# A change to a kernel

A Trainium2 kernel in raw Bass. Each change is traced through the code before it is run; then its result is given, and at the end why.

## The inputs

From the reference program:

~~~python
kernel_name = 'mk_prb_d1_jaxref_r4_b561d4'
_drawn_inputs = setup_inputs
def setup_inputs(seed: int=0):
    np.random.seed(seed)
    _w = jnp.asarray
    def _L0_attn_setup():
        import jax, jax.numpy as jnp
        import numpy as np
        D_MODEL = 512
        NUM_HEADS = 16
        DK = D_MODEL // NUM_HEADS
        key = jax.random.key(seed)
        kx, kq, kk, kv, ko = jax.random.split(key, 5)
        s = 1.0 / np.sqrt(D_MODEL)
        return {'x': jax.random.normal(kx, (4, 512, D_MODEL), dtype=jnp.float32), 'Wq': jax.random.normal(kq, (D_MODEL, D_MODEL), dtype=jnp.float32) * s, 'Wk': jax.random.normal(kk, (D_MODEL, D_MODEL), dtype=jnp.float32) * s, 'Wv': jax.random.normal(kv, (D_MODEL, D_MODEL), dtype=jnp.float32) * s, 'Wo': jax.random.normal(ko, (D_MODEL, D_MODEL), dtype=jnp.float32) * s}
    _L0_attn_in = _L0_attn_setup()
    def _L0_ffn_setup():
        import jax, jax.numpy as jnp
        import numpy as np
        B, S, H, I = (1, 64, 512, 1536)
        def _quantized_matmul(x, w, scale):
            wq = w.astype(jnp.float8_e4m3fn).astype(x.dtype)
            y = jnp.einsum('bsi,io->bso', x, wq)
            return y * scale
        key = jax.random.key(seed)
        ks = jax.random.split(key, 7)
        return {'x': jax.random.normal(ks[0], (B, S, H), dtype=jnp.float32), 'gate_w': jax.random.normal(ks[1], (H, I), dtype=jnp.float32) * 0.02, 'up_w': jax.random.normal(ks[2], (H, I), dtype=jnp.float32) * 0.02, 'down_w': jax.random.normal(ks[3], (I, H), dtype=jnp.float32) * 0.02, 'gate_scale': jax.random.uniform(ks[4], (I,), dtype=jnp.float32, minval=0.5, maxval=1.5), 'up_scale': jax.random.uniform(ks[5], (I,), dtype=jnp.float32, minval=0.5, maxval=1.5), 'down_scale': jax.random.uniform(ks[6], (H,), dtype=jnp.float32, minval=0.5, maxval=1.5)}
    _L0_ffn_in = _L0_ffn_setup()
    _d = {'L0_attn_x': _L0_attn_in['x'], 'L0_attn_Wq': _L0_attn_in['Wq'], 'L0_attn_Wk': _L0_attn_in['Wk'], 'L0_attn_Wv': _L0_attn_in['Wv'], 'L0_attn_Wo': _L0_attn_in['Wo'], 'L0_ffn_gate_w': _L0_ffn_in['gate_w'], 'L0_ffn_up_w': _L0_ffn_in['up_w'], 'L0_ffn_down_w': _L0_ffn_in['down_w'], 'L0_ffn_gate_scale': _L0_ffn_in['gate_scale'], 'L0_ffn_up_scale': _L0_ffn_in['up_scale'], 'L0_ffn_down_scale': _L0_ffn_in['down_scale']}
    _x0 = _d['L0_attn_x']
    _d['L0_attn_x'] = jax.random.normal(jax.random.fold_in(jax.random.key(seed), 1), (4, 1024, 512), dtype=_x0.dtype)
    del _x0
    return _d
def setup_inputs(seed=0):
    import zlib
    import numpy as np
    out = dict(_drawn_inputs(seed))
    spreads = {}
    factors = {}
    for name, (base, spread) in spreads.items():
        noise = np.random.default_rng([zlib.crc32(name.encode()), seed]).standard_normal(out[name].shape)
        drawn = base * np.exp(spread * noise) if base else spread * noise
        out[name] = jnp.asarray(drawn.astype(out[name].dtype))
    for name, factor in factors.items():
        out[name] = (out[name] * factor).astype(out[name].dtype)
    return out
~~~

## The kernel

This version passes the check below. Parts that the changes do not touch are left out, as marked.

~~~python
from contextlib import ExitStack
import concourse.bass as bass
from concourse import mybir
F32 = mybir.dt.float32
F16 = mybir.dt.float16
BF16 = mybir.dt.bfloat16
I32 = mybir.dt.int32
U32 = mybir.dt.uint32
ALU = mybir.AluOpType
ACT = mybir.ActivationFunctionType
AX = mybir.AxisListType
ds = bass.ds
P = 128
B, S, D = 4, 1024, 512
H, DK = 16, 32
INNER = 1536
KC = D // P
FC = INNER // P
NH = B * H
TILE = 512
NT = B * S // TILE
NB = TILE // P
QB = S // P
VE = 2 * DK + 2
VN = 2 * DK + 1
HI, LO = 0, 1
# ... lines 27 to 32 left out
MSCALE = 1024.0
MASKED = -3.0e38
HEADS_PER_IT = 4
NIT = NH // HEADS_PER_IT
LAG = S // (2 * P)
FT = 2 * P
# ... lines 39 to 44 left out
FF_LOADED = {(0, 11): ((0, 1), (1, 1)),
             **{(t, 5): ((2, t),) for t in range(1, NT - 1)},
# ... lines 47 to 63 stand in the diff
        for key, q0, w in pieces:
# ... lines 65 to 79 stand in the diff
DOWN_PIECES = 6
ADD_DOWN_STEP = {5: 0, 14: 1}
GATE_STEP = {4: 0, 6: 1, 8: 2, 14: 3, 16: 4, 18: 5, 19: 6, 23: 7, 25: 8, 27: 9, 31: 10, 33: 11}
# ... lines 83 to 89 stand in the diff
ADD_OUT_STEP = {23: 0, 31: 1}
def at_step(table, it, k):
# ... lines 92 to 97 stand in the diff
        eng.wait_ge(sem, value)
class Rows:
    pass
def load_head(sp, rows, n, i):
    for dst, dram, parts in ((rows.q_st[i], rows.q_dram, (HI, LO, HI)), (rows.k_st[i], rows.k_dram, (HI, HI, LO))):
        for r, w in enumerate(parts):
            sp.dma_start(dst[r * DK:(r + 1) * DK, :], dram[w, ds(n, 1)].rearrange("a d t -> (a d) t")
                         ).then_inc(rows.q_loaded[i], 16)
def load_v(sp, rows, n, i):
    sp.dma_start(rows.v_sb[i][:, :, :], rows.v_dram[ds(n, 1)].rearrange("a p k e -> p (a k) e")
# ... lines 108 to 114 stand in the diff
        blk, k0, w = M_UNITS[u]
        wait(pe, rows.m_red, NM * m + u + 1 - len(banks))
        nc.tensor.matmul(banks[u % len(banks)][:, 0:w], rows.q_st[i][part, blk * P:(blk + 1) * P],
                         rows.k_st[i][part, k0:k0 + w], start=True, stop=True).then_inc(rows.m_mm, 1)
def row_maxima(nc, dve, rows, banks, m, par, units):
    mx = rows.mx[par]
    for u in units:
        i, k0, w = M_UNITS[u]
        if u == 0 and m > 1:
            dve.wait_ge(rows.m_hi, m - 1)
            dve.wait_ge(rows.m_lo, m - 1)
        if len(banks) > 2:
            wait(dve, rows.m_red, NM * m + u - 1)
        src = banks[u % len(banks)][:, 0:w]
        at = mx[:, i:i + 1]
        if k0 + w == (i + 1) * P:
            if k0:
                dve.wait_ge(rows.m_red, NM * m + M_UNITS.index((i, 0, 512)) + 1)
            dve.wait_ge(rows.m_mm, NM * m + u + 1)
            ins = nc.vector.tensor_tensor_reduce(
                out=rows.junk[u % 2][:, 0:w], in0=src, in1=rows.mask[:, 512 - w:512], scale=1.0,
                scalar=at if k0 else MASKED, op0=ALU.add, op1=ALU.max, accum_out=at)
        else:
            dve.wait_ge(rows.m_mm, NM * m + u + 1)
            ins = nc.vector.tensor_reduce(at, src, AX.X, ALU.max)
        ins.then_inc(rows.m_red, 1)
# ... lines 141 to 164 stand in the diff
    GC = INNER // 2
# ... lines 166 to 169 left out
    with ExitStack() as ctx:
        def sb(name, shape, dt):
            return ctx.enter_context(nc.sbuf_tensor(name, shape, dt))
        def sem(name):
            return ctx.enter_context(nc.semaphore(name))
# ... lines 175 to 433 left out
        def _(dve):
# ... lines 435 to 557 left out
            def feed_forward_factors():
# ... lines 559 to 570 left out
                nc.vector.tensor_scalar(half_gs[:, :], gs[:, :], 0.5, None, ALU.mult)
                nc.vector.scalar_tensor_tensor(c_ff[:, :], gs[:, :], bound[:, 3:4], us[:, :], ALU.mult, ALU.mult)
# ... lines 573 to 578 stand in the diff
                          6: ("magnitude 0",), 7: ("add 0",), 8: ("off 0", "magnitude 1"), 9: ("add 1",), 11: ("off 1",)}
# ... lines 580 to 638 left out
        def _(pe):
# ... lines 640 to 710 left out
            pe.wait_ge(rows.m_red, 2 * NM)
            pe.wait_ge(ffspread, 1)
# ... lines 713 to 721 stand in the diff
        def sb(name, shape, dt):
            return ctx.enter_context(nc.sbuf_tensor(name, shape, dt))
        def sem(name):
            return ctx.enter_context(nc.semaphore(name))
        rows.q_st.append(sb("q_st3", [3 * DK + 2, S], F16))
        rows.k_st.append(sb("k_st3", [3 * DK + 2, S], F16))
        for i in (2, 3):
# ... lines 729 to 735 stand in the diff
        a_part = sb("a_part", [P, 2, D], F16)
        a_t = sb("a_t", [P, 2, KC, P], F16)
# ... lines 738 to 744 stand in the diff
        o_sb = [sb(f"o_sb{i}", [P, D], F32) for i in range(2)]
# ... lines 746 to 751 stand in the diff
        xb_loaded = sem("xb_loaded")
        out_stored = [sem(f"out_stored{i}") for i in range(2)]
        ones_set = sem("ones_set2")
        e_mm = sem("e_mm")
        exp_done = sem("exp_done")
        diag_done = sem("diag_done")
# ... lines 758 to 763 stand in the diff
# ... lines 764 to 766 left out
        fu_done = sem("fu_done")
        fuse_hi = sem("fuse_hi")
        fuse_lo = sem("fuse_lo")
# ... lines 770 to 777 left out
# ... lines 778 to 794 stand in the diff
# ... lines 795 to 800 left out
        def _(sp):
            def load_tile(t):
                sp.dma_start(xt[:, :, :, :].rearrange("p w k t -> p (w k) t"),
                             xn_dram[ds(t, 1)].rearrange("a p w k t -> p (a w k) t")).then_inc(xt_loaded, 16)
# ... lines 805 to 829 stand in the diff
# ... lines 830 to 835 left out
            for r in range(NIT - LAG, NIT):
                for i in range(2):
# ... lines 838 to 852 stand in the diff
                pool.wait_ge(xb_loaded, 16 * (t + 1))
                nc.gpsimd.tensor_tensor(at, ff_out[:, :], at, ALU.add).then_inc(res_done, 1)
# ... lines 855 to 892 stand in the diff
                for i in range(2):
# ... lines 894 to 953 stand in the diff
                    wait(act, turn_mm, late(i, r) - 1)
                    nc.scalar.copy(late_part[i][:, HI, :], attention_rows(i, r)).then_inc(split_link, 1)
        @block.vector
        def _(dve):
            def normalise(n, half):
                batch, head = n // H, n % H
# ... lines 960 to 987 left out
            def swiglu(f, t):
                g = FC * t + f
                dve.wait_ge(tanh_done, g + 1)
                wait(dve, fu_done, g)
# ... lines 992 to 1023 stand in the diff
            for half in range(2):
                normalise(NH - 1, half)
# ... lines 1026 to 1038 left out
        def _(pe):
# ... lines 1040 to 1061 stand in the diff
                    pe.wait_ge(v_loaded[s], 16 * uses)
                pe.wait_ge(p_lo_dve, len(DVE_LOW) * n + low_parts(DVE_LOW, units - 1))
                pe.wait_ge(p_lo_pool, len(POOL_LOW) * n + low_parts(POOL_LOW, units - 1))
            def feed_forward(h, f, it):
# ... lines 1066 to 1069 left out
                for part in (HI, LO):
                    for kc in range(KC):
                        mm = nc.tensor.matmul(ff_bank[f % 2][:, h * FT:(h + 1) * FT],
                                              (wg8, wu8)[h][:, kc, f * P:(f + 1) * P], xt[:, part, kc, :],
                                              start=(part == HI and kc == 0), stop=(part == LO and kc == KC - 1))
                if h == 1:
                    mm.then_inc(ff_mm, 1)
# ... lines 1077 to 1083 stand in the diff
                                              start=(f == 0 and part == HI), stop=(f == FC - 1 and part == LO))
                if piece == DOWN_PIECES - 1:
                    mm.then_inc(down_mm, 1)
# ... lines 1087 to 1094 left out
            def project(i, piece, r, out=misc, src=a_t):
                products = [(ap, wp, kc) for ap, wp in TERMS for kc in range(KC)]
                for m, (ap, wp, kc) in list(enumerate(products))[piece * 4:piece * 4 + 4]:
                    mm = nc.tensor.matmul(out[:, :], src[:, ap, kc, :], wo_t[:, wp, kc, :],
                                          start=(m == 0), stop=(m == len(products) - 1))
                if piece == PROJ_PIECES - 1:
                    mm.then_inc(op_mm, 1)
            def iteration(it, with_out):
                first = it == 0
# ... lines 1104 to 1125 stand in the diff
                                pe.wait_ge(o_ready, 2 * r + s - 1)
                            else:
                                pe.wait_ge(mt_copied, n + 1)
# ... lines 1129 to 1144 left out
            over_iterations(iteration)
# ... lines 1146 to 1156 stand in the diff
            for piece in range(DOWN_PIECES):
                down(1, piece, NIT - 1)
# ... lines 1159 to 1166 left out
            def last_iteration(r, more):
                last_turn(1, r)
                last_project(0, r)
# ... lines 1170 to 1176 stand in the diff
def build(nc, x, wq, wk, wv, wo, gate_w, up_w, down_w, gate_s, up_s, down_s, out):
    q_dram = nc.dram_tensor("q_parts", (2, NH, DK, S), F16, kind="Internal").ap()
    k_dram = nc.dram_tensor("k_parts", (2, NH, DK, S), F16, kind="Internal").ap()
    v_dram = nc.dram_tensor("v_parts", (NH, P, QB, VE), F16, kind="Internal").ap()
    xn_dram = nc.dram_tensor("xn_parts", (NIT, P, 2, KC, FT), F16, kind="Internal").ap()
    with ExitStack() as ctx:
        def sb(name, shape, dt):
# ... lines 1184 to 1193 stand in the diff
        rows = Rows()
        rows.q_dram, rows.k_dram, rows.v_dram = q_dram, k_dram, v_dram
        rows.q_st = [sb(f"q_st{i}", [3 * DK + 2, S], F16) for i in range(3)]
        rows.k_st = [sb(f"k_st{i}", [3 * DK + 2, S], F16) for i in range(3)]
# ... lines 1198 to 1207 stand in the diff
        rows.m_mm = sem("m_mm")
        rows.m_red = sem("m_red")
        rows.m_hi = sem("m_hi")
        rows.m_lo = sem("m_lo")
        rows.m_neg_set = sem("m_neg_set")
# ... lines 1213 to 1219 stand in the diff
    import numpy as _np
# ... lines 1221 to 1225 left out
    for name in _INS:
        a = _np.ascontiguousarray(inputs[name])
        arrays[f"in_{name}"] = a
        args.append(nc.dram_tensor(f"in_{name}", a.shape, _mybir.dt.from_np(a.dtype), kind="ExternalInput").ap())
    args.append(nc.dram_tensor("out_0", (B, S, D), F32, kind="ExternalOutput").ap())
# ... lines 1231 to 1233 left out
~~~

## The check

Each version is built for the chip and then run in the instruction-level simulator with its race detector on. The run must end, and the outputs must be finite and agree with the reference within bounds. A version can fail by a data race, a semaphore race, a deadlock, NaN or inf, wrong values, a read of memory that it has not written, or a refusal by the build. The simulator fills memory that was never written with NaN and refuses most reads of bytes that still belong to an earlier tile.

## Change 1, to the kernel above

~~~diff
--- before.py
+++ after.py
@@ -47,17 +47,20 @@
              **{(t, 7): ((0, t + 1),) for t in range(1, NT - 1)},
              **{(t, 11): ((1, t + 1),) for t in range(1, NT - 1)}, (NT - 1, 3): ((2, NT - 1),)}
 HEADS_LOADED = {(2, 3): 0, (2, 6): 1, (3, 3): 2}
-EARLY_MAXIMA = ({c: (2 * (c - 3), 2 * (c - 3) + 1) for c in range(3, 9)},
-                {c: (2 * (c - 2), 2 * (c - 2) + 1) for c in range(2, 8)})
-M_UNITS = ([(i, 0, (i + 1) * P) for i in range(4)]
-           + [(i, k0, (i + 1) * P - 512 if k0 else 512)
-              for i, k0 in ((4, 0), (5, 0), (4, 512), (6, 0), (5, 512), (7, 0), (6, 512), (7, 512))])
-E_UNITS = [[(0, 0, 512)], [(1, 128, 384), (3, 384, 128)], [(2, 256, 256), (6, 768, 256)],
-           [(0, 512, 512)], [(1, 512, 512)], [(2, 512, 512)], [(3, 512, 512)],
-           [(4, 512, 512)], [(5, 640, 384), (7, 896, 128)]]
+EARLY_MAXIMA = ({c: (2 * (c - 3), 2 * (c - 3) + 1) for c in range(3, 7)},
+                {c: (2 * (c - 2), 2 * (c - 2) + 1) for c in range(2, 6)})
+MB = 6
+MQ = MB * P
+ROWS = (6, 7)
+M_UNITS = ([(i, 0, (i + 1) * P) for i in range(4)] + [(4, 0, 512), (5, 0, 512), (4, 512, P), (5, 512, 2 * P)])
+E_UNITS = [[(0, 0, 512)], [(1, 128, 384), (3, 384, 128)], [(2, 256, 256), (4, 512, 256)],
+           [(0, 512, 256), (1, 512, 256)], [(2, 512, 256), (3, 512, 256)], [(5, 640, 128)]]
 NM, NE = len(M_UNITS), len(E_UNITS)
-DIAGONAL = {0: 0, 1: 384, 2: 256, 7: 0, 8: 384}
+UNIT_WIDTH = [sum(w for _, _, w in pieces) for pieces in E_UNITS]
+DIAGONAL = {0: 0, 1: 384, 2: 256, 5: 0}
 ND = len(DIAGONAL)
+PT_AT = [2 * P * sum(i + 1 for i in ROWS[:r]) for r in range(len(ROWS))]
+PT_SIZE = 2 * P * sum(i + 1 for i in ROWS)
 def p_column(j, i):
     for u, pieces in enumerate(E_UNITS):
         at = u * 512
@@ -65,15 +68,26 @@
             if key == j and q0 <= i * P < q0 + w:
                 return at + i * P - q0
             at += w
-POOL_LOW = (1, 2, 3, 4, 5, 6, 7)
+U = 9
+STEPS = HEADS_PER_IT * U
+POOL_LOW = (1, 2, 4)
 DVE_LOW = tuple(u for u in range(NE) if u not in POOL_LOW)
-RING = 6
-FU = 3
-STEPS = HEADS_PER_IT * NE
+RING = 5
+FU = 2
+FP = FC // 2
+E_STEP = {0: 0, 1: 1, 2: 2, 6: 3, 7: 4, 8: 5}
+HIGH_STEP = {1: 0, 2: 1, 3: 2, 7: 3, 8: 4, 9: 5}
+LOW_STEP = {2: 0, 3: 1, 4: 2, 8: 3, 9: 4, 10: 5}
+ROW_SCORES_STEP = {0: 0, 3: 1}
+ROW_MAX_STEP = {0: 0, 3: 1}
+ROW_EXP_STEP = {2: 0, 5: 1}
+ROW_HIGH_STEP = {3: 0, 5: 1}
+ROW_LOW_STEP = {4: 0, 6: 1}
 def low_parts(units, k):
     return len(units) * (k // NE) + sum(u <= k % NE for u in units)
-M_STEP = {1: (0, 1), 2: (2,), 3: (3,), 4: (4,), 5: (5, 6), 6: (7, 8), 7: (9, 10), 8: (11,)}
-PV_STEP = {1: (0, 1), 2: (2,), 3: (3,), 5: (4,), 6: (5,), 7: (6,), 8: (7,)}
+M_STEP = {3: (0, 1), 4: (2,), 5: (3, 4), 6: (5,), 7: (6, 7)}
+PV_STEP = {1: (0, 1), 2: (2,), 3: (3,), 5: (7,), 6: (6,), 7: (5,), 8: (4,)}
+FIRST_ROW, LAST_ROW = (0, 7), (3, 4)
 ROW_STEP = {6: 0, 15: 1, 24: 2, 32: 3}
 DOWN_STEP = {0: [(0, 0), (0, 1)], 1: [(0, 2)], 2: [(0, 3)], 3: [(0, 4)], 4: [(0, 5)],
              9: [(1, 0), (1, 1)], 10: [(1, 2)], 11: [(1, 3)], 12: [(1, 4)], 13: [(1, 5)]}
@@ -83,7 +97,7 @@
 UP_STEP = {5: 0, 7: 1, 13: 2, 15: 3, 17: 4, 18: 5, 22: 6, 24: 7, 26: 8, 27: 9, 31: 10, 34: 11}
 TANH_STEP = {k + 1: f for k, f in UP_STEP.items()}
 SWIGLU_STEP = {k + 2: f for k, f in UP_STEP.items()}
-FUSE_STEP = {**{k + 3: f for k, f in UP_STEP.items() if f > 1}, 14: 0, 15: 1}
+FUSE_STEP = {**{k + 3: f // 2 for k, f in UP_STEP.items() if f > 1 and f % 2 == 1}, 15: 0}
 SPLIT_STEP = {12: 0, 20: 1}
 PROJ_STEP = {20: [(0, 0)], 21: [(0, 1)], 22: [(0, 2)], 28: [(1, 0)], 29: [(1, 1)], 30: [(1, 2)]}
 PROJ_PIECES = 3
@@ -92,6 +106,11 @@
     found = [(table[k], it)] if k in table else []
     if k + STEPS in table and it > 0:
         found.append((table[k + STEPS], it - 1))
+    return found
+def of_head(table, n, u):
+    found = [(table[u], n)] if u in table else []
+    if u + U in table and n > 0:
+        found.append((table[u + U], n - 1))
     return found
 def wait(eng, sem, value):
     if value > 0:
@@ -108,7 +127,7 @@
                  ).then_inc(rows.v_loaded[i], 16)
 def store_row(sp, rows, i, m):
     sp.wait_ge(rows.mt_copied, m)
-    sp.dma_start(rows.q_st[i][3 * DK:3 * DK + 2, :], rows.m_row[i % 2][:, :]).then_inc(rows.row_loaded[i], 16)
+    sp.dma_start(rows.q_st[i][3 * DK:3 * DK + 2, 0:MQ], rows.m_row[i % 2][:, :]).then_inc(rows.row_loaded[i], 16)
 def maxima_scores(nc, pe, rows, banks, m, i, units):
     part = slice(0, 3 * DK)
     for u in units:
@@ -141,24 +160,24 @@
 def high_maxima(nc, act, rows, m, par):
     act.wait_ge(rows.m_red, NM * (m + 1))
     wait(act, rows.mt_mm, m)
-    nc.scalar.mul(rows.m_part[:, 0:8], rows.mx[par][:, :], -1.0 / MSCALE).then_inc(rows.m_hi, 1)
+    nc.scalar.mul(rows.m_part[:, 0:MB], rows.mx[par][:, :], -1.0 / MSCALE).then_inc(rows.m_hi, 1)
 def low_maxima(nc, pool, rows, m, par):
     pool.wait_ge(rows.m_red, NM * (m + 1))
     nc.gpsimd.tensor_scalar(rows.m_neg[:, :], rows.mx[par][:, :], -1.0 / MSCALE, None, ALU.mult).then_inc(rows.m_neg_set, 1)
     pool.wait_ge(rows.m_neg_set, m + 1)
     pool.wait_ge(rows.m_hi, m + 1)
-    nc.gpsimd.tensor_tensor(rows.m_part[:, 8:16], rows.m_neg[:, :], rows.m_part[:, 0:8],
+    nc.gpsimd.tensor_tensor(rows.m_part[:, MB:2 * MB], rows.m_neg[:, :], rows.m_part[:, 0:MB],
                             ALU.subtract).then_inc(rows.m_lo, 1)
 def turn_maxima(nc, pe, rows, misc, ident, m):
     pe.wait_ge(rows.m_lo, m + 1)
-    nc.tensor.transpose(misc[0:16, 0:P // 2].bitcast(F16), rows.m_part[:, :], ident[:, :]).then_inc(rows.mt_mm, 1)
+    nc.tensor.transpose(misc[0:2 * MB, 0:P // 2].bitcast(F16), rows.m_part[:, :], ident[:, :]).then_inc(rows.mt_mm, 1)
 def copy_row(nc, dve, rows, misc, m, i, last_use):
     dve.wait_ge(rows.mt_mm, m + 1)
     wait(dve, rows.row_loaded[(i + 2) % 4], 16 * last_use)
-    nc.vector.tensor_copy(rows.m_row[i % 2][:, :], misc[0:16, 0:P // 2].bitcast(F16)).then_inc(rows.mt_copied, 1)
+    nc.vector.tensor_copy(rows.m_row[i % 2][:, :], misc[0:2 * MB, 0:P // 2].bitcast(F16)).then_inc(rows.mt_copied, 1)
 def prepare(nc, x, weights, ffn, scales, xn_dram, keep, rows, bank):
-    wo_t, wg8, wu8, wd8, ident, s_exp, c_out, half_gs, c_ff, ds_row = (
-        keep[n] for n in ("wo_t", "wg8", "wu8", "wd8", "ident", "s_exp", "c_out", "half_gs", "c_ff", "ds_row"))
+    wo_t, wg8, wu8, wd8, ident, s_exp, s_neg, c_out, half_gs, c_ff, ds_row = (
+        keep[n] for n in ("wo_t", "wg8", "wu8", "wd8", "ident", "s_exp", "s_neg", "c_out", "half_gs", "c_ff", "ds_row"))
     gate_w, up_w, down_w = ffn
     q_dram, k_dram, v_dram = rows.q_dram, rows.k_dram, rows.v_dram
     x_v = x.rearrange("b (u k p) d -> (b u) p k d", k=NB, p=P)
@@ -573,6 +592,7 @@
                 step(nc.vector.tensor_scalar(ds_row[:, :], ds_row[:, :], bound[:, 2:3], None, ALU.mult), 16)
             def factors_of_weights():
                 step(nc.vector.tensor_tensor(s_exp[:, :], w_pow[:, 0:1], w_pow[:, 1:2], ALU.mult), 1)
+                nc.vector.tensor_scalar(s_neg[:, :], s_exp[:, :], -(float(DK) ** -0.5), None, ALU.mult)
                 step(nc.vector.tensor_scalar(s_exp[:, :], s_exp[:, :], float(DK) ** -0.5, None, ALU.mult), 2)
                 step(nc.vector.tensor_tensor(c_out[:, :], w_pow[:, 2:3], w_pow[:, 3:4], ALU.mult), 3)
             first_tile = {0: ("max 2",), 1: ("power 2",), 2: ("statistics",), 3: ("low 2",), 4: ("normalise",),
@@ -713,9 +733,9 @@
             nc.tensor.matmul(bank[0][:, :], ones[:, :], spread[:, :, :].rearrange("p n q -> p (n q)"), start=True,
                              stop=True).then_inc(ffmax_mm, 1)
             pe.wait_ge(k_ones_set, 3)
-def attend(nc, x, out, xn_dram, keep, rows, bank):
-    wo_t, wg8, wu8, wd8, ident, s_exp, c_out, half_gs, c_ff, ds_row = (
-        keep[n] for n in ("wo_t", "wg8", "wu8", "wd8", "ident", "s_exp", "c_out", "half_gs", "c_ff", "ds_row"))
+def attend(nc, x, out, xn_dram, keep, rows, pair, bank):
+    wo_t, wg8, wu8, wd8, ident, s_exp, s_neg, c_out, half_gs, c_ff, ds_row = (
+        keep[n] for n in ("wo_t", "wg8", "wu8", "wd8", "ident", "s_exp", "s_neg", "c_out", "half_gs", "c_ff", "ds_row"))
     x_v = x.rearrange("b (i p) d -> (b i) p d", p=P)
     out_v = out.rearrange("b (i p) d -> (b i) p d", p=P)
     with ExitStack() as ctx:
@@ -729,7 +749,13 @@
             rows.v_sb.append(sb(f"v_sb{i}", [P, QB, VE], F16))
         q_st, k_st, v_sb = rows.q_st, rows.k_st, rows.v_sb
         p32 = [sb(f"p32_{i}", [P, 512], F32) for i in range(RING)]
-        probs = [sb(f"probs{i}", [P, 2, NE * 512], F16) for i in range(2)]
+        probs = [sb(f"probs{i}", [P, 2, sum(UNIT_WIDTH)], F16) for i in range(2)]
+        row32 = [sb(f"row32_{i}", [P, (ROWS[i] + 1) * P], F32) for i in range(2)]
+        row16 = [sb(f"row16_{i}", [P, 2 * (ROWS[i] + 1) * P], F16) for i in range(2)]
+        p_t = sb("p_t", [P, PT_SIZE], F16)
+        row_bias = sb("row_bias", [P, 2], F32)
+        mask_bf = sb("mask_bf", [P, P], mybir.dt.bfloat16)
+        ident_bf = sb("ident_bf", [P, P], mybir.dt.bfloat16)
         rsum = sb("rsum", [P, QB // 2], F32)
         o_low = sb("o_low", [P, QB // 2, DK], F32)
         attn = sb("attn", [P, 2, QB, D], F32)
@@ -738,7 +764,7 @@
         xt = sb("xt", [P, 2, KC, FT], F16)
         th = [sb(f"th{i}", [P, FT], F32) for i in range(2)]
         ga = sb("ga", [P, FT], F32)
-        fu = [sb(f"fu{i}", [P, FT], F32) for i in range(FU)]
+        fu = [sb(f"fu{i}", [P, 2 * FT], F32) for i in range(FU)]
         fuse = sb("fuse", [P, 2, FC, FT], F16)
         ff_out = sb("ff_out", [P, D], F32)
         res = keep["res"]
@@ -746,6 +772,8 @@
         st_bank, m_bank = bank[0:2], bank[2:4]
         o_bank, ff_bank, misc = bank[4], bank[5:7], bank[7]
         o_half = o_bank[:, 0:QB // 2 * VN].rearrange("p (i e) -> p i e", e=VN)
+        row_top = o_bank[:, QB // 2 * VN:QB // 2 * VN + 2]
+        row_bank = (pair[1], pair[0])
         o_sum = o_bank[:, 512 - QB // 2 * DK:512].rearrange("p (i d) -> p i d", d=DK)
         q_loaded, v_loaded, row_loaded, mt_copied = rows.q_loaded, rows.v_loaded, rows.row_loaded, rows.mt_copied
         xt_loaded = sem("xt_loaded")
@@ -758,6 +786,15 @@
         p_hi = sem("p_hi")
         p_lo_dve = sem("p_lo_dve")
         p_lo_pool = sem("p_lo_pool")
+        bf_set = sem("bf_set")
+        row_mm = sem("row_mm")
+        row_red = sem("row_red")
+        row_bias_set = sem("row_bias_set")
+        row_exp = sem("row_exp")
+        row_hi = sem("row_hi")
+        row_lo = sem("row_lo")
+        row_used = sem("row_used")
+        row_turned = [sem(f"row_turned{i}") for i in range(2)]
         pv_mm = sem("pv_mm")
         o_link = sem("o_link")
         o_done = sem("o_done")
@@ -778,17 +815,20 @@
         op_mm = sem("op_mm")
         o_ready = sem("o_ready")
         block = ctx.enter_context(nc.Block())
+        def fuse_pair(part, p):
+            return fuse[:, part, 2 * p:2 * p + 2, :].rearrange("p f t -> p (f t)")
         def over_iterations(step):
             for it in range(NIT):
                 step(it, it >= LAG)
-        def take_low(eng, ops, units, it, k, signal):
-            if k % NE not in units or (it == 0 and k < 0):
+        def take_low(eng, ops, units, u, n, signal):
+            if u not in units:
                 return
-            s, u = k // NE, k % NE
-            at = slice(u * 512, (u + 1) * 512)
-            eng.wait_ge(p_hi, STEPS * it + k + 1)
-            ops.tensor_tensor(probs[s % 2][:, LO, at], p32[k % RING][:, :], probs[s % 2][:, HI, at],
+            e, at = NE * n + u, slice(u * 512, u * 512 + UNIT_WIDTH[u])
+            eng.wait_ge(p_hi, e + 1)
+            ops.tensor_tensor(probs[n % 2][:, LO, at], p32[e % RING][:, 0:UNIT_WIDTH[u]], probs[n % 2][:, HI, at],
                               ALU.subtract).then_inc(signal, 1)
+        def row_width(r):
+            return (ROWS[r] + 1) * P
         late_part = [probs[0][:, HI, i * 2 * D:(i + 1) * 2 * D].rearrange("p (w d) -> p w d", w=2)
                      for i in range(2)]
         late_t = [probs[0][:, LO, i * 2 * D:(i + 1) * 2 * D].rearrange("p (w k t) -> p w k t", w=2, k=KC)
@@ -805,25 +845,36 @@
             for i in range(2):
                 sp.sem_inc(out_stored[i], 16)
             load_tile(0)
+            def turn_row(n, r):
+                sp.wait_ge(row_lo, 2 * n + r + 1)
+                wait(sp, row_used, 2 * n - r)
+                w = 2 * row_width(r)
+                sp.dma_start_transpose(p_t[:, PT_AT[r]:PT_AT[r] + w].rearrange("p (b t) -> p b t", t=P),
+                                       row16[r][:, :]).then_inc(row_turned[r], 16)
             def iteration(it, with_out):
                 for s in range(HEADS_PER_IT):
                     n = 4 * it + s
-                    wait(sp, e_mm, NE * n)
-                    load_head(sp, rows, (n + 3) % NH, (s + 3) % 4)
-                    wait(sp, pv_mm, 2 * (n - 1))
-                    load_v(sp, rows, (n + 2) % NH, (s + 2) % 4)
+                    if n + 3 < NH:
+                        wait(sp, e_mm, NE * n)
+                        load_head(sp, rows, n + 3, (s + 3) % 4)
+                    if n + 2 < NH:
+                        wait(sp, pv_mm, 2 * (n - 1))
+                        load_v(sp, rows, n + 2, (s + 2) % 4)
                     if with_out and s in (2, 3):
                         store_out(2 * (it - LAG) + s - 2, s - 2, it - LAG)
                     if s == 3:
                         sp.wait_ge(keep["v_stored"], 16 * NT)
                         sp.dma_start(res[:, ds(it % 4 * 2, 2), :],
                                      x_v[ds(2 * it, 2)].rearrange("a p d -> p a d")).then_inc(xb_loaded, 16)
-                    store_row(sp, rows, (s + 1) % 4, n + 2)
+                    if n + 1 < NH:
+                        store_row(sp, rows, (s + 1) % 4, n + 2)
                     if with_out and s in (1, 2):
                         turn_attention(s - 1, it - LAG)
-                    if s == 3:
+                    for r in range(2):
+                        turn_row(n, r)
+                    if s == 3 and it < NIT - 1:
                         sp.wait_ge(ff_mm, FC * (it + 1))
-                        load_tile((it + 1) % NIT)
+                        load_tile(it + 1)
             def turn_attention(i, r):
                 sp.wait_ge(split_done, 2 * r + i + 1)
                 wait(sp, op_mm, 2 * r + i)
@@ -838,15 +889,18 @@
                     store_out(2 * r + i, i, r)
             for i in range(2):
                 sp.wait_ge(out_stored[i], 16 * (NIT + 1))
-                sp.wait_ge(row_loaded[i], 16 * (NIT + (i == 0)))
+                sp.wait_ge(row_turned[i], 16 * NH)
             for i in range(4):
-                sp.wait_ge(q_loaded[i], 96 * (NIT + (i < 3)))
-                sp.wait_ge(v_loaded[i], 16 * (NIT + (i < 2)))
-            sp.wait_ge(xt_loaded, 16 * (NIT + 1))
+                sp.wait_ge(q_loaded[i], 96 * NIT)
+                sp.wait_ge(v_loaded[i], 16 * NIT)
+                sp.wait_ge(row_loaded[i], 16 * NIT)
+            sp.wait_ge(xt_loaded, 16 * NIT)
             sp.wait_ge(turned, 16 * 2 * (NIT - LAG))
         @block.gpsimd
         def _(pool):
             pool.sem_inc(res_done, 1)
+            nc.gpsimd.tensor_copy(mask_bf[:, :], rows.mask[:, 512 - P:512]).then_inc(bf_set, 1)
+            nc.gpsimd.tensor_copy(ident_bf[:, :], ident[:, :]).then_inc(bf_set, 1)
             def add_down(i, t):
                 at = res[:, ds(t % 4 * 2 + i, 1), :].rearrange("p a d -> p (a d)")
                 pool.wait_ge(dn_link, 2 * t + i + 1)
@@ -855,38 +909,50 @@
             def low_of_attention(i, r, part, rows):
                 pool.wait_ge(split_link, 2 * r + i + 1)
                 nc.gpsimd.tensor_tensor(part[:, LO, :], rows, part[:, HI, :], ALU.subtract).then_inc(split_done, 1)
-            def low_of_fuse(f, t):
-                pool.wait_ge(fuse_hi, FC * t + f + 1)
-                nc.gpsimd.tensor_tensor(fuse[:, LO, f, :], fu[f % FU][:, :], fuse[:, HI, f, :],
+            def low_of_fuse(p, t):
+                pool.wait_ge(fuse_hi, FP * t + p + 1)
+                nc.gpsimd.tensor_tensor(fuse_pair(LO, p), fu[p % FU][:, :], fuse_pair(HI, p),
                                         ALU.subtract).then_inc(fuse_lo, 1)
+            def select(u, n):
+                if u not in DIAGONAL:
+                    return
+                pool.wait_ge(exp_done, NE * n + u + 1)
+                blocks = 2 if DIAGONAL[u] else 1
+                step = DIAGONAL[u] or P
+                at = p32[(NE * n + u) % RING][:, :].rearrange("p (b q) -> p b q", q=P)
+                at = at[:, 0:(blocks - 1) * (step // P) + 1:step // P, :]
+                nc.gpsimd.affine_select(out=at, in_=at, compare_op=ALU.is_ge, fill=0.0, base=0,
+                                        pattern=[[0, blocks], [1, P]], channel_multiplier=-1).then_inc(diag_done, 1)
+            def low_of_row(r, n):
+                pool.wait_ge(row_hi, 2 * n + r + 1)
+                w = row_width(r)
+                nc.gpsimd.tensor_tensor(row16[r][:, w:2 * w], row32[r][:, :], row16[r][:, 0:w],
+                                        ALU.subtract).then_inc(row_lo, 1)
             def iteration(it, with_out):
                 for s in range(HEADS_PER_IT):
-                    for u in range(NE):
-                        if u in DIAGONAL:
-                            pool.wait_ge(exp_done, NE * (4 * it + s) + u + 1)
-                            blocks = 2 if DIAGONAL[u] else 1
-                            step = DIAGONAL[u] or P
-                            at = p32[(s * NE + u) % RING][:, :].rearrange("p (b q) -> p b q", q=P)
-                            at = at[:, 0:(blocks - 1) * (step // P) + 1:step // P, :]
-                            nc.gpsimd.affine_select(out=at, in_=at, compare_op=ALU.is_ge, fill=0.0, base=0,
-                                                    pattern=[[0, blocks], [1, P]], channel_multiplier=-1
-                                                    ).then_inc(diag_done, 1)
-                        take_low(pool, nc.gpsimd, POOL_LOW, it, s * NE + u - 2, p_lo_pool)
-                        if u == 2:
-                            low_maxima(nc, pool, rows, 4 * it + s + 1, (s + 1) % 2)
-                        for f, ti in at_step(FUSE_STEP, it, s * NE + u):
-                            low_of_fuse(f, ti)
-                        if s * NE + u in ADD_DOWN_STEP and it > 0:
-                            add_down(ADD_DOWN_STEP[s * NE + u], it - 1)
-                        if with_out and s * NE + u - 1 in SPLIT_STEP:
-                            i, r = SPLIT_STEP[s * NE + u - 1], it - LAG
+                    n = 4 * it + s
+                    for u in range(U):
+                        k = s * U + u
+                        if u in E_STEP:
+                            select(E_STEP[u], n)
+                        for unit, head in of_head(LOW_STEP, n, u):
+                            take_low(pool, nc.gpsimd, POOL_LOW, unit, head, p_lo_pool)
+                        if u in ROW_LOW_STEP:
+                            low_of_row(ROW_LOW_STEP[u], n)
+                        if u == 2 and n + 1 < NH:
+                            low_maxima(nc, pool, rows, n + 1, (s + 1) % 2)
+                        for p, ti in at_step(FUSE_STEP, it, k):
+                            low_of_fuse(p, ti)
+                        if k in ADD_DOWN_STEP and it > 0:
+                            add_down(ADD_DOWN_STEP[k], it - 1)
+                        if with_out and k - 1 in SPLIT_STEP:
+                            i, r = SPLIT_STEP[k - 1], it - LAG
                             low_of_attention(i, r, a_part, attention_rows(i, r))
             over_iterations(iteration)
-            for k in (STEPS - 2, STEPS - 1):
-                take_low(pool, nc.gpsimd, POOL_LOW, NIT - 1, k, p_lo_pool)
+            take_low(pool, nc.gpsimd, POOL_LOW, 4, NH - 1, p_lo_pool)
             for k in range(STEPS, STEPS + 3):
-                for f, t in at_step(FUSE_STEP, NIT - 1, k):
-                    low_of_fuse(f, t)
+                for p, t in at_step(FUSE_STEP, NIT - 1, k):
+                    low_of_fuse(p, t)
             for i in range(2):
                 add_down(i, NIT - 1)
             for r in range(NIT - LAG, NIT):
@@ -894,60 +960,73 @@
                     low_of_attention(i, r, late_part[i], attention_rows(i, r))
         @block.scalar
         def _(act):
-            def take_high(it, k):
-                if it == 0 and k < 0:
-                    return
-                s, u = k // NE, k % NE
-                act.wait_ge(exp_done, STEPS * it + k + 1)
+            def take_high(u, n):
+                e, w = NE * n + u, UNIT_WIDTH[u]
+                act.wait_ge(exp_done, e + 1)
                 if u in DIAGONAL:
-                    act.wait_ge(diag_done, ND * (HEADS_PER_IT * it + s) + sorted(DIAGONAL).index(u) + 1)
+                    act.wait_ge(diag_done, ND * n + sorted(DIAGONAL).index(u) + 1)
                 if u == 0:
-                    wait(act, pv_mm, 2 * (HEADS_PER_IT * it + s - 1))
-                nc.scalar.copy(probs[s % 2][:, HI, u * 512:(u + 1) * 512], p32[k % RING][:, :]).then_inc(p_hi, 1)
+                    wait(act, pv_mm, 2 * (n - 1))
+                nc.scalar.copy(probs[n % 2][:, HI, u * 512:u * 512 + w], p32[e % RING][:, 0:w]).then_inc(p_hi, 1)
+            def exponentials(u, n):
+                e, w = NE * n + u, UNIT_WIDTH[u]
+                act.wait_ge(e_mm, e + 1)
+                old = e - RING
+                wait(act, p_lo_pool, low_parts(POOL_LOW, old))
+                wait(act, p_lo_dve, low_parts(DVE_LOW, old))
+                nc.scalar.activation(p32[e % RING][:, 0:w], st_bank[u % 2][:, 0:w],
+                                     ACT.Exp, scale=s_exp[:, :]).then_inc(exp_done, 1)
+            def exponentials_of_row(r, n):
+                act.wait_ge(row_bias_set, 2 * n + r + 1)
+                wait(act, row_lo, 2 * (n - 1) + r + 1)
+                nc.scalar.activation(row32[r][:, :], row_bank[r][:, 0:row_width(r)], ACT.Exp,
+                                     bias=row_bias[:, r:r + 1], scale=s_exp[:, :]).then_inc(row_exp, 1)
+            def high_of_row(r, n):
+                act.wait_ge(row_exp, 2 * n + r + 1)
+                wait(act, row_turned[r], 16 * n)
+                nc.scalar.copy(row16[r][:, 0:row_width(r)], row32[r][:, :]).then_inc(row_hi, 1)
             def tanh_of_gate(f, t):
                 g = FC * t + f
                 act.wait_ge(ff_mm, g + 1)
                 wait(act, ga_done, g - 1)
                 nc.scalar.activation(th[f % 2][:, :], ff_bank[f % 2][:, 0:FT], ACT.Tanh,
                                      scale=half_gs[:, f:f + 1]).then_inc(tanh_done, 1)
-            def high_of_fuse(f, t):
-                act.wait_ge(fu_done, FC * t + f + 1)
-                if f == 0:
+            def high_of_fuse(p, t):
+                act.wait_ge(fu_done, FC * t + 2 * p + 2)
+                if p == 0:
                     wait(act, down_mm, 2 * t)
-                nc.scalar.copy(fuse[:, HI, f, :], fu[f % FU][:, :]).then_inc(fuse_hi, 1)
+                nc.scalar.copy(fuse_pair(HI, p), fu[p % FU][:, :]).then_inc(fuse_hi, 1)
             def iteration(it, with_out):
                 for s in range(HEADS_PER_IT):
                     n = HEADS_PER_IT * it + s
-                    for u in range(NE):
-                        k = s * NE + u
-                        e = NE * n + u
-                        act.wait_ge(e_mm, e + 1)
-                        old = k - RING
-                        if old % NE in POOL_LOW:
-                            wait(act, p_lo_pool, HEADS_PER_IT * len(POOL_LOW) * it + low_parts(POOL_LOW, old))
-                        else:
-                            wait(act, p_lo_dve, HEADS_PER_IT * len(DVE_LOW) * it + low_parts(DVE_LOW, old))
-                        nc.scalar.activation(p32[k % RING][:, :], st_bank[(s + u) % 2][:, :],
-                                             ACT.Exp, scale=s_exp[:, :]).then_inc(exp_done, 1)
-                        take_high(it, k - 1)
-                        if u == 1:
+                    for u in range(U):
+                        k = s * U + u
+                        if u in E_STEP:
+                            exponentials(E_STEP[u], n)
+                        for unit, head in of_head(HIGH_STEP, n, u):
+                            take_high(unit, head)
+                        if u in ROW_EXP_STEP:
+                            exponentials_of_row(ROW_EXP_STEP[u], n)
+                        if u in ROW_HIGH_STEP:
+                            high_of_row(ROW_HIGH_STEP[u], n)
+                        if u == 1 and n + 1 < NH:
                             high_maxima(nc, act, rows, n + 1, (s + 1) % 2)
                         for f, t in at_step(TANH_STEP, it, k):
                             tanh_of_gate(f, t)
-                        for f, t in at_step(FUSE_STEP, it, k):
-                            high_of_fuse(f, t)
+                        for p, t in at_step(FUSE_STEP, it, k):
+                            high_of_fuse(p, t)
                         if with_out and k in SPLIT_STEP:
                             i, r = SPLIT_STEP[k], it - LAG
                             act.wait_ge(o_done, 2 * HEADS_PER_IT * it)
                             wait(act, turned, 16 * (2 * r + i))
                             nc.scalar.copy(a_part[:, HI, :], attention_rows(i, r)).then_inc(split_link, 1)
             over_iterations(iteration)
-            take_high(NIT - 1, STEPS - 1)
+            take_high(NE - 1, NH - 1)
             for k in range(STEPS, STEPS + 3):
                 for f, t in at_step(TANH_STEP, NIT - 1, k):
                     tanh_of_gate(f, t)
-                for f, t in at_step(FUSE_STEP, NIT - 1, k):
-                    high_of_fuse(f, t)
+                for p, t in at_step(FUSE_STEP, NIT - 1, k):
+                    high_of_fuse(p, t)
             act.wait_ge(o_done, 2 * NH)
             for r in range(NIT - LAG, NIT):
                 for i in range(2):
@@ -992,32 +1071,44 @@
                 nc.vector.scalar_tensor_tensor(ga[:, :], th[f % 2][:, :], 1.0, ff_bank[f % 2][:, 0:FT],
                                                ALU.add, ALU.mult).then_inc(ga_done, 1)
                 dve.wait_ge(ga_done, g + 1)
-                wait(dve, fuse_lo, g - FU + 1)
-                nc.vector.scalar_tensor_tensor(fu[f % FU][:, :], ff_bank[f % 2][:, FT:2 * FT], c_ff[:, f:f + 1],
+                if f % 2 == 0:
+                    wait(dve, fuse_lo, g // 2 - FU + 1)
+                at = fu[f // 2 % FU][:, f % 2 * FT:(f % 2 + 1) * FT]
+                nc.vector.scalar_tensor_tensor(at, ff_bank[f % 2][:, FT:2 * FT], c_ff[:, f:f + 1],
                                                ga[:, :], ALU.mult, ALU.mult).then_inc(fu_done, 1)
+            def maximum_of_row(r, n):
+                dve.wait_ge(row_mm, 2 * n + r + 1)
+                nc.vector.tensor_reduce(row_top[:, r:r + 1], row_bank[r][:, 0:row_width(r)], AX.X, ALU.max
+                                        ).then_inc(row_red, 1)
+                dve.wait_ge(row_red, 2 * n + r + 1)
+                nc.vector.tensor_scalar(row_bias[:, r:r + 1], row_top[:, r:r + 1], s_neg[:, 0:1], None, ALU.mult
+                                        ).then_inc(row_bias_set, 1)
             nc.vector.memset(k_st[3][3 * DK:3 * DK + 2, :], MSCALE).then_inc(ones_set, 1)
             def iteration(it, with_out):
                 for s in range(HEADS_PER_IT):
                     n = 4 * it + s
-                    for u in range(NE):
-                        k = s * NE + u
+                    for u in range(U):
+                        k = s * U + u
                         if u == 4 and n > 0:
                             normalise(n - 1, 0)
                         for f, t in at_step(SWIGLU_STEP, it, k):
                             swiglu(f, t)
-                        row_maxima(nc, dve, rows, m_bank, n + 2, s % 2, M_STEP.get(u, ()))
-                        take_low(dve, nc.vector, DVE_LOW, it, k - 2, p_lo_dve)
-                        if k in ROW_STEP:
+                        if u in ROW_MAX_STEP:
+                            maximum_of_row(ROW_MAX_STEP[u], n)
+                        if n + 2 < NH:
+                            row_maxima(nc, dve, rows, m_bank, n + 2, s % 2, M_STEP.get(u, ()))
+                        for unit, head in of_head(LOW_STEP, n, u):
+                            take_low(dve, nc.vector, DVE_LOW, unit, head, p_lo_dve)
+                        if k in ROW_STEP and n + 1 < NH:
                             copy_row(nc, dve, rows, misc, n + 1, (s + 1) % 4, it if s == 0 else it + 1)
-                        if u == NE - 1 and n > 0:
+                        if u == U - 1 and n > 0:
                             normalise(n - 1, 1)
                         if with_out and k in ADD_OUT_STEP:
                             add_output(ADD_OUT_STEP[k], it - LAG)
                         if k in ADD_DOWN_STEP and it > 0:
                             scale_down(ADD_DOWN_STEP[k], it - 1)
             over_iterations(iteration)
-            for k in (STEPS - 2, STEPS - 1):
-                take_low(dve, nc.vector, DVE_LOW, NIT - 1, k, p_lo_dve)
+            take_low(dve, nc.vector, DVE_LOW, NE - 1, NH - 1, p_lo_dve)
             for k in range(STEPS, STEPS + 3):
                 for f, t in at_step(SWIGLU_STEP, NIT - 1, k):
                     swiglu(f, t)
@@ -1040,22 +1131,46 @@
             def scores(n, s, u):
                 e = NE * n + u
                 wait(pe, exp_done, e - 1)
+                if u == 3:
+                    pe.wait_ge(row_exp, 2 * n + 2)
                 at = 0
                 for j, q0, w in E_UNITS[u]:
-                    mm = nc.tensor.matmul(st_bank[(s + u) % 2][:, at:at + w], k_st[s][:, j * P:(j + 1) * P],
+                    mm = nc.tensor.matmul(st_bank[u % 2][:, at:at + w], k_st[s][:, j * P:(j + 1) * P],
                                           q_st[s][:, q0:q0 + w], start=True, stop=True)
                     at += w
                 mm.then_inc(e_mm, 1)
+            def scores_of_row(n, s, r):
+                if r == 0:
+                    pe.wait_ge(rows.m_red, NM * min(n + 2, NH))
+                else:
+                    pe.wait_ge(exp_done, NE * n + 3)
+                part, i, w = slice(0, 3 * DK), ROWS[r], row_width(r)
+                for at, size in ((0, 512), (512, w - 512)):
+                    nc.tensor.matmul(row_bank[r][:, at:at + size], q_st[s][part, i * P:(i + 1) * P],
+                                     k_st[s][part, at:at + size], start=True, stop=at == 0)
+                if n == r == 0:
+                    pe.wait_ge(bf_set, 2)
+                nc.tensor.matmul(row_bank[r][:, w - P:w], ident_bf[:, :], mask_bf[:, :], start=False,
+                                 stop=True).then_inc(row_mm, 1)
+            def probabilities(n, i, j, part):
+                if i in ROWS:
+                    at = PT_AT[ROWS.index(i)] + part * (i + 1) * P + j * P
+                    return p_t[:, at:at + P]
+                at = p_column(j, i)
+                return probs[n % 2][:, part, at:at + P]
             def values(n, s, i):
-                if i % (QB // 2) == 0:
+                if i in FIRST_ROW:
                     wait(pe, o_done, 2 * n + i // (QB // 2))
+                if i in ROWS:
+                    pe.wait_ge(row_turned[ROWS.index(i)], 16 * (n + 1))
                 for j in range(i + 1):
-                    at = p_column(j, i)
                     for part in (HI, LO):
-                        mm = nc.tensor.matmul(o_half[:, i % (QB // 2), :], probs[s % 2][:, part, at:at + P],
+                        mm = nc.tensor.matmul(o_half[:, i % (QB // 2), :], probabilities(n, i, j, part),
                                               v_sb[s][:, j, 0:VN], start=(j == 0 and part == HI),
                                               stop=(j == i and part == LO))
-                if i % (QB // 2) == QB // 2 - 1:
+                if i in ROWS:
+                    mm.then_inc(row_used, 1)
+                if i in LAST_ROW:
                     mm.then_inc(pv_mm, 1)
             def start_values(n, s, uses, units):
                 if units < NE:
@@ -1077,7 +1192,7 @@
             def down(i, piece, t):
                 units = range(piece * FC // DOWN_PIECES, (piece + 1) * FC // DOWN_PIECES)
                 if i == 0:
-                    pe.wait_ge(fuse_lo, FC * t + units[-1] + 1)
+                    pe.wait_ge(fuse_lo, FP * t + units[-1] // 2 + 1)
                 for f in units:
                     for part in (HI, LO):
                         mm = nc.tensor.matmul(misc[:, :], fuse[:, part, f, i * P:(i + 1) * P], wd8[:, f, :],
@@ -1104,22 +1219,28 @@
                 r = it - LAG
                 for s in range(HEADS_PER_IT):
                     n = 4 * it + s
-                    for u in range(NE):
-                        k = s * NE + u
+                    for u in range(U):
+                        k = s * U + u
                         if u == 0:
                             pe.wait_ge(row_loaded[s], 16 * (it + 1))
                         if s == 3 and u == 0 and first:
                             pe.wait_ge(ones_set, 1)
-                        scores(n, s, u)
-                        if u == 1:
-                            pe.wait_ge(q_loaded[(s + 2) % 4], 96 * ((it + 1) if s < 2 else (it + 2)))
-                        maxima_scores(nc, pe, rows, m_bank, n + 2, (s + 2) % 4, M_STEP.get(u, ()))
+                        if u in E_STEP:
+                            scores(n, s, E_STEP[u])
+                        if u in ROW_SCORES_STEP:
+                            scores_of_row(n, s, ROW_SCORES_STEP[u])
+                        if n + 2 < NH:
+                            units = M_STEP.get(u, ())
+                            if 0 in units:
+                                pe.wait_ge(q_loaded[(s + 2) % 4], 96 * ((it + 1) if s < 2 else (it + 2)))
+                                pe.wait_ge(row_exp, 2 * n + 1)
+                            maxima_scores(nc, pe, rows, m_bank, n + 2, (s + 2) % 4, units)
                         if n > 0:
                             if u in (1, 5):
                                 start_values(n - 1, (s + 3) % 4, it if s == 0 else it + 1, 3 if u == 1 else NE)
                             for i in PV_STEP.get(u, ()):
                                 values(n - 1, (s + 3) % 4, i)
-                        if k in ROW_STEP:
+                        if k in ROW_STEP and n + 1 < NH:
                             if s in (0, 1) and not first:
                                 pe.wait_ge(dn_link, 2 * it - 1 + s)
                             elif s in (2, 3) and with_out:
@@ -1146,11 +1267,11 @@
             start_values(NH - 1, 3, NIT, 3)
             for i in range(3):
                 values(NH - 1, 3, i)
-            pe.wait_ge(mt_copied, NH + 1)
+            pe.wait_ge(o_ready, 2 * (NIT - LAG))
             for piece in range(DOWN_PIECES - 1):
                 down(0, piece, NIT - 1)
             start_values(NH - 1, 3, NIT, NE)
-            for i in range(3, QB):
+            for i in (3, 7, 6, 5, 4):
                 values(NH - 1, 3, i)
             down(0, DOWN_PIECES - 1, NIT - 1)
             pe.wait_ge(dn_link, 2 * NIT - 1)
@@ -1170,7 +1291,7 @@
                 if more:
                     last_turn(0, r + 1)
                 last_project(1, r)
-            pe.wait_ge(rows.m_red, NM * (NH + 2))
+            pe.wait_ge(row_exp, 2 * NH)
             last_turn(0, NIT - LAG)
             for r in range(NIT - LAG, NIT):
                 last_iteration(r, r < NIT - 1)
@@ -1184,10 +1305,13 @@
             return ctx.enter_context(nc.sbuf_tensor(name, shape, dt))
         def sem(name):
             return ctx.enter_context(nc.semaphore(name))
-        bank = [ctx.enter_context(nc.psum_tensor(f"bank{i}", [P, 512], F32)) for i in range(8)]
+        pair = [ctx.enter_context(nc.psum_tensor(f"pair{i}", [P, 2 * 512], F32)) for i in range(2)]
+        bank = [pair[i // 2][:, i % 2 * 512:(i % 2 + 1) * 512] for i in range(4)]
+        bank += [ctx.enter_context(nc.psum_tensor(f"bank{i}", [P, 512], F32)) for i in range(4, 8)]
         keep = {"wo_t": sb("wo_t", [P, 2, KC, D], F16), "wg8": sb("wg8", [P, KC, INNER], F16),
                 "wu8": sb("wu8", [P, KC, INNER], F16), "wd8": sb("wd8", [P, FC, D], F16),
                 "ident": sb("ident", [P, P], F16), "s_exp": sb("s_exp", [P, 1], F32),
+                "s_neg": sb("s_neg", [P, 1], F32),
                 "c_out": sb("c_out", [P, 1], F32), "half_gs": sb("half_gs", [P, FC], F32),
                 "c_ff": sb("c_ff", [P, FC], F32), "ds_row": sb("ds_row", [P, D], F32),
                 "res": sb("res", [P, QB, D], F32), "v_stored": sem("v_stored")}
@@ -1198,10 +1322,10 @@
         rows.v_sb = [sb(f"v_sb{i}", [P, QB, VE], F16) for i in range(2)]
         rows.mask = sb("mask", [P, 512], F32)
         rows.junk = [sb(f"junk{i}", [P, 512], mybir.dt.bfloat16) for i in range(2)]
-        rows.mx = [sb(f"mx{i}", [P, 8], F32) for i in range(2)]
-        rows.m_neg = sb("m_neg", [P, 8], F32)
-        rows.m_part = sb("m_part", [P, 16], F16)
-        rows.m_row = [sb(f"m_row{i}", [16, P], F16) for i in range(2)]
+        rows.mx = [sb(f"mx{i}", [P, MB], F32) for i in range(2)]
+        rows.m_neg = sb("m_neg", [P, MB], F32)
+        rows.m_part = sb("m_part", [P, 2 * MB], F16)
+        rows.m_row = [sb(f"m_row{i}", [2 * MB, P], F16) for i in range(2)]
         rows.q_loaded = [sem(f"q_loaded{i}") for i in range(4)]
         rows.v_loaded = [sem(f"v_loaded{i}") for i in range(4)]
         rows.row_loaded = [sem(f"row_loaded{i}") for i in range(4)]
@@ -1213,7 +1337,7 @@
         rows.mt_mm = sem("mt_mm")
         rows.mt_copied = sem("mt_copied")
         prepare(nc, x, (wq, wk, wv, wo), (gate_w, up_w, down_w), (gate_s, up_s, down_s), xn_dram, keep, rows, bank)
-        attend(nc, x, out, xn_dram, keep, rows, bank)
+        attend(nc, x, out, xn_dram, keep, rows, pair, bank)
 _INS = ["L0_attn_x", "L0_attn_Wq", "L0_attn_Wk", "L0_attn_Wv", "L0_attn_Wo", "L0_ffn_gate_w", "L0_ffn_up_w",
         "L0_ffn_down_w", "L0_ffn_gate_scale", "L0_ffn_up_scale", "L0_ffn_down_scale"]
 def kernel(**inputs):
~~~

### Trace

1. Hunks in order.
- Constants: `NM` 12→8, `NE` 9→6, `MB=6`, `ROWS=(6,7)`, `UNIT_WIDTH`=[512,512,512,512,512,128], `PT_AT`=[0,1792], `PT_SIZE`=3840.
- Step tables: `U=9`, `RING=5`, `FU=2`, `FP=6`, new `M_STEP`, `PV_STEP`, `ROW_*_STEP`.
- `FUSE_STEP` counts pairs; `of_head` added.
- `store_row`, the maxima helpers and `copy_row` shrink to 6 blocks (`0:MQ`, `2*MB`).
- `factors_of_weights`: new write of `s_neg`.
- `attend`: new `row32`, `row16`, `p_t`, `row_bias`, `mask_bf`, `ident_bf`; `fu` doubled; `row_top` in `o_bank`; `row_bank=(pair[1], pair[0])`; new semaphores `bf_set`, `row_*`.
- `take_low` indexed by `e`.
- SP: `turn_row`, wrap-around loads removed, final counts.
- Pool: bf16 copies, `select`, `low_of_row`, paired `low_of_fuse`.
- ACT: `exponentials`, `exponentials_of_row`, `high_of_row`.
- DVE: `swiglu` into `fu` halves, `maximum_of_row`.
- PE: `scores_of_row`, `probabilities`, `values` order and increments, `down` wait, tail waits.
- `build`: banks 0–3 become two pairs; `s_neg`; smaller `mx`, `m_*`.

2. `factors_of_weights`. Three consecutive DVE instructions:
- A: `step(tensor_tensor(s_exp, w_pow.., mult), 1)` writes `s_exp`.
- B: `tensor_scalar(s_neg, s_exp, ...)` reads `s_exp`, with no `step`, no increment, no wait.
- C: `step(tensor_scalar(s_exp, s_exp, ...), 2)` overwrites `s_exp`.

The body of `step` is left out. Its use shows that the kernel orders A before C by a count. Suppose `step` waits after A. Then B's read of A's result is ordered. B still signals nothing, and no wait names B before C writes `s_exp`. C follows B only by queue position. Suppose instead `step` waits before its own instruction. Then B reads `s_exp` with no wait on A. The Trainium skill, "VectorE: DVE Perf Modes", states that the drain between DVE ops is no visibility fence and that a read straight after a same-engine write was seen stale. For write after read on one engine the Trainium skill does not say. The kernel itself guards such pairs: `swiglu` has `wait(dve, fu_done, g)` before rewriting `ga`, which the same engine read. On either reading, one pair on `s_exp` has no semaphore between its accesses. This runs once, in `prepare`, on every schedule.

3. `row_top` is columns 260–261 of `o_bank` (4·65=260). `o_half` is columns 0–259 of the same bank, on all 128 partitions. DVE `maximum_of_row(r, n)` writes and reads `row_top` with `dve.wait_ge(row_mm, 2*n+r+1)` as its only wait on PE. Take n=1, r=0. PE increments `row_mm` to 3 at u=0. At u=1 it runs `values(0, 3, 0)` and `values(0, 3, 1)` into `o_half`. These are gated by `start_values` (head 0's low parts) and `wait(pe, o_done, 0)`, which emits nothing. Does any PE wait cover `row_red` or `row_bias_set` first? The first is `pe.wait_ge(row_exp, 2*n+1)` at u=3. So the DVE reduce over 896 columns, writing into bank 4, is unordered with the PE writes to bank 4. For r=1 (u=3), `values(n-1, .., 3)` follows `scores_of_row` in the same step, again with no wait on `row_red` 2n+2. The Trainium skill, "PSUM — Partial Sum Buffer", says two engines on one bank and quadrant collide even at different addresses. This is a bank conflict from n=1 onward.

4. `row_bank[0]` = banks 2–3, shared with `m_bank`. `scores_of_row` r=0 waits `m_red >= 8*min(n+2,64)`. For n=0 that is 16, the early maxima. For n=5 it is 56, all units of head 6, issued at u=3..7 of head 4. For n=62 and n=63 it is 512. The maxima matmuls wait `row_exp >= 2n+1`, which follows `row_bias_set` and hence the DVE read. Reuse across heads: `m_red` for head n+1 implies those matmuls ran after `row_exp` 2(n-1)+1. For n=63 no maxima ran in head 62, but `scores(62, u=3)` waited `row_exp >= 126`. These banks are covered.

5. `row_bank[1]` = `st_bank`. r=1 waits `exp_done >= 6n+3`, so units 0–2 have been read. Unit 3 waits `row_exp >= 2n+2`, and units 4 and 5 follow on PE. ACT reaches `exponentials_of_row(1)` at u=5 without needing `e_mm` unit 3, which comes at u=6. No cycle arises.

6. Mask accumulation. The second matmul has `start=True` on the pair's second bank, covering 384 columns (r=0) or 512 (r=1). The mask matmul adds on `w-P:w` = 768–895 or 896–1023, whose bits are set, so it accumulates. `bf_set >= 2` precedes its first use. `MASKED` = −3e38 is finite in bf16. Scaled in the exponential it yields 0.

7. `row_bias`, `row32`, `row16`, `p_t`.
- `row_bias[r]` is rewritten for head n after `row_mm`, and PE had waited `row_exp >= 2n` in head n−1. Closed.
- `row32[r]` is rewritten after `row_lo >= 2(n-1)+r+1`.
- `row16` HI waits `row_turned[r] >= 16n`. The LO half follows through `row_hi`.
- `turn_row` waits `row_used >= 2n-r`. Block 7 increments first (2m+1) and block 6 second (2m+2). For r=1, head n−1's block 7 gives 2n−1. For r=0 the count is 2n. Both match.
- `turn_attention` and `turn_row` both issue from SP, one transpose stream.

8. Deadlock through `store_row` before `turn_row`. For n=0, `store_row(.., 2)` waits `mt_copied >= 2`, from `copy_row` of head 1 at k=6. PE needs `row_turned[1] >= 16` only at head 1, u=5. At s=3, `copy_row` is at k=32 (u=5), and PE's turn follows `values(.., 7)` of the previous head, whose `turn_row` was issued earlier. The chain ends.

9. Ring. `exponentials` with e waits the low parts up to e−5 on both engines. Unit 0 at step 0 needs unit 1 of the previous head, long finished. Unit 3 (e=6n+3) needs unit 4 of head n−1, whose low is at step 9, that is u=0. It arrives in time. The tail takes Pool unit 4, ACT high 5 and DVE low 5 (`DVE_LOW`=(0,3,5)), which completes the counts.

10. Fuse. `FUSE_STEP` = {20:1, 25:2, 29:3, 30:4, 37:5, 15:0}. Odd f have `UP_STEP` keys 15 (f=3), 18, 24, 27, 34, so the keys are in fact 18, 21, 27, 30, 37, and 15 for pair 0. `swiglu` f=4 (step 19) waits `fuse_lo >= 6t+1`, set at step 15. f=6 (24) needs pair 1 (18). f=10 (33) needs pair 3 (27). All come earlier.

11. Final counts. `q_loaded`: heads 0–2 are loaded in `prepare` and 3–63 here, 16 per slot, 96·16. `row_loaded`: head 0 earlier plus 1–63, 16 each. `xt_loaded` gets 16 loads and `row_turned` 64 each. All agree.

12. `q_st` rows 96–97, columns 768–1023, are no longer written. `E_UNITS` reaches at most column 768, and `scores_of_row` reads `part` 0:96 only. No unwritten read.

13. Space. `probs` shrinks by 15,360 bytes per partition (36,864→21,504). Added: `row32` 7,680, `row16` 7,680, `p_t` 7,680, `fu` +1,024, bf16 tiles 512, about 24.6 KB. The net growth is about 9 KB. The total of `prepare` cannot be formed from the printed lines. PSUM stays at 8 banks.

14. Weighing. No deadlock or wrong index shows. Two unordered pairs stand. The `s_exp` access around the unsignalled `s_neg` instruction is met first, in `prepare`, on every schedule. The bank-4 conflict between `row_top` and `o_half` follows from head 1. A refusal for space or for the new transpose shape remains possible but is not shown. The forecast is a data race.

Verdict before the run: it fails with a data race (chance of passing: 8 in 100).

### Result

The version failed with a data race.

~~~text
PsumBankConflict: PSUM bank conflict (core 0): DVE WRITE(bank4) and the earlier PE WRITE(bank4) both use PSUM bank 4, partitions 0-31, and nothing orders them: the earlier instruction is PE instruction #1411 and engine DVE is only synchronized with PE instructions through #1403.
Prior Instruction I-15483 :  PE Matmult out=[dt.float32@bank4_set+65:[[512, 128], [1, 65]]] in=[dt.float16@v_sb0_set+66:[[528, 128], [1, 65]], dt.float16@probs0_set+3200:[[5376, 128], [1, 128]]] start_tensor_calc=False stop_tensor_calc=True tile_size=(128, 128) tile_position=(0, 0) 
Current Instruction I-10929 : DVE TensorReduce wait:S[row_mm]>=3 out=[dt.float32@bank4_set+260:[[512, 128], [1, 1]]] in=[dt.float32@pair1_set:[[1024, 128], [1, 896]]] op=AluOpType.max axis=AxisListType.X  update:S[row_red]++1
~~~

## Trying a fix

Step 3 found it: DVE's TensorReduce on `row_mm`>=3 writes `row_top` (bank4+260), while PE #1411 writes `o_half` (bank4+65); DVE is synchronized only through #1403. The maximum can have a home outside PSUM; `row_bias` suits, being already free behind `row_mm`.

~~~diff
--- before.py
+++ after.py
@@ -773,5 +773,4 @@
         o_bank, ff_bank, misc = bank[4], bank[5:7], bank[7]
         o_half = o_bank[:, 0:QB // 2 * VN].rearrange("p (i e) -> p i e", e=VN)
-        row_top = o_bank[:, QB // 2 * VN:QB // 2 * VN + 2]
         row_bank = (pair[1], pair[0])
         o_sum = o_bank[:, 512 - QB // 2 * DK:512].rearrange("p (i d) -> p i d", d=DK)
@@ -1079,8 +1078,8 @@
             def maximum_of_row(r, n):
                 dve.wait_ge(row_mm, 2 * n + r + 1)
-                nc.vector.tensor_reduce(row_top[:, r:r + 1], row_bank[r][:, 0:row_width(r)], AX.X, ALU.max
+                nc.vector.tensor_reduce(row_bias[:, r:r + 1], row_bank[r][:, 0:row_width(r)], AX.X, ALU.max
                                         ).then_inc(row_red, 1)
                 dve.wait_ge(row_red, 2 * n + r + 1)
-                nc.vector.tensor_scalar(row_bias[:, r:r + 1], row_top[:, r:r + 1], s_neg[:, 0:1], None, ALU.mult
+                nc.vector.tensor_scalar(row_bias[:, r:r + 1], row_bias[:, r:r + 1], s_neg[:, 0:1], None, ALU.mult
                                         ).then_inc(row_bias_set, 1)
             nc.vector.memset(k_st[3][3 * DK:3 * DK + 2, :], MSCALE).then_inc(ones_set, 1)
~~~

Neither maximum instruction touches bank 4 any more. The reduce for head n follows `row_mm`, behind PE's wait for `row_exp` >= 2n, so ACT has read the old bias; `row_red` orders the in-place scaling and ACT still waits for `row_bias_set`. No space or count changes. The risk is a second fault that the early stop hid, in the transposes, the tail or the `s_neg` handling; the traced counts make that the smaller chance. Chance of passing: 77 in 100.

The patched version passed the check.

The run confirms that the patch cures the race: both maximum instructions now work in `row_bias`, whose earlier read is covered through `row_exp` and `row_mm`. It gives up only the separate home of the unscaled maximum; no wait is added and no part of the change is undone. It does not settle the `s_neg` order on a chip, where the patched version was not run. No other printed place needs the same mend.

## Why change 1 failed

The rule that decides comes from the Trainium skill, "PSUM — Partial Sum Buffer": two engines on one bank and quadrant collide even at different columns. Before the change the row maxima went to `rows.mx` in SBUF, so they never met the matmuls into `o_half`. A chip would be harmed whenever the two accesses overlap: the page reports a collision error and mostly dropped VectorE writes.

The trace in hindsight. The data race was forecast, but ranked under the wrong cause. Step 14 called the `s_exp` pair "met first, in `prepare`, on every schedule"; the run reported no race there, and the patched version keeps that line and passes. Step 2 had allowed for either order in the left-out body of `step`, and its pair between the `s_neg` instruction and the overwrite of `s_exp` does not turn on it. Step 3 found the reported pair, but wrote the calls as `values(0, 3, 0)` and `values(0, 3, 1)`; the slot is `(s + 3) % 4` = 0 for s=1. Step 10 opened with keys "{20:1, 25:2, 29:3, 30:4, 37:5, 15:0}" and corrected them to 18, 21, 27, 30, 37 and 15. Step 13 left out `p32`: `RING` goes from 6 to 5 tiles of 2,048 bytes per partition, so the net growth is about 7 KB, not 9. The doubts of steps 13 and 14 about space and transpose shape are settled: the build accepted both.

To carry over. When a change puts a small scratch result of VectorE or ScalarE into spare columns of a PSUM bank that matmuls also write, check the waits in both directions per bank and quadrant, not per address.
